# A change to a kernel

A Trainium2 kernel in raw Bass. Each change is traced through the code before it is run; then its result is given, and at the end why.

## The inputs

From the reference program:

~~~python
kernel_name = 'mk_cond_resid_d4_seqx_r8_7d1d31'
~~~

The reference program's inputs, by name, type and shape:

~~~text
x: float32 [32, 128, 128]
itok_B_0_7: int32 [32]
itok_B_0_2: int32 [32]
itok_B_0_6: int32 [32]
fside_BxSxS_0: float32 [32, 128, 128]
itok_B_0_5: int32 [32]
L0_cond_weight: float32 [8, 128, 128]
L0_cond_bias: float32 [8, 128]
L1_cond_wi: float32 [5, 128, 512]
L1_cond_wo: float32 [5, 512, 128]
L1_cond_swi: float32 [2, 128, 512]
L1_cond_swo: float32 [2, 512, 128]
L1_cond_g1: float32 [384, 128]
L1_cond_g2: float32 [128, 3]
L2_cond_down_w: float32 [8, 128, 128]
L2_cond_down_b: float32 [8, 128]
L2_cond_up_w: float32 [8, 128, 128]
L2_cond_up_b: float32 [8, 128]
L2_cond_ln_g: float32 [8, 128]
L2_cond_ln_b: float32 [8, 128]
L3_cond_braak_embed: float32 [6, 128]
~~~

## The kernel

This version passes the check below. Parts that the changes do not touch are left out, as marked.

~~~python
from contextlib import ExitStack
import concourse.bass as bass
from concourse import mybir
F32 = mybir.dt.float32
F32R = mybir.dt.float32r
I32 = mybir.dt.int32
ALU = mybir.AluOpType
ACT = mybir.ActivationFunctionType
AX = mybir.AxisListType
GB = 4
UNIT = [(0, 0), (0, 1), 0, (0, 2), (0, 3), 1, (1, 0), (1, 1), 2, (1, 2), (1, 3), 3]
UNITS = len(UNIT)
NSH = 8
EPS = 1e-5
RSQRT_MAGIC = float(0x5F3759DF)
NEWTON = 3
HEAD = 1
LN_STEPS = 3 + 3 * NEWTON
WARM = 8
WRAP_FIRST, WRAP_LAST = 2, 7
def after(eng, sem, count):
    if isinstance(count, int) and count <= 0:
        return
    eng.wait_ge(sem, count)
def is_shared(t):
    return isinstance(UNIT[t], tuple)
def shared_until(t):
    return sum(is_shared(u) for u in range(t + 1))
def step_of(n):
    return [u for u in range(UNITS) if is_shared(u)][n]
class Slot:
    def __init__(self, i, p, h, prep, mlp, prev, attn):
        self.i, self.p, self.h = i, p, h
        self.prep = prep
        self.mlp = mlp
        self.prev = prev
        self.attn = attn
class Part:
    def __init__(self, n, batches=range(GB), free=None, banks=None):
        self.n, self.batches, self.banks = n, batches, banks
        self.free = n - 1 if free is None else free
        self.small = slice(batches[0], batches[-1] + 1)
        self.cols = slice(batches[0] * 128, (batches[-1] + 1) * 128)
    def bank(self, piece):
        return self.banks[piece]
def run_slots(eng, body, before_slot=None, tail=None):
    for i, flags in ((-1, (1, 0, 0, 0)), (0, (1, 1, 0, 0)), (1, (1, 1, 1, 0))):
        if before_slot:
            before_slot(i)
        body(Slot(i, i % 2, i // 2, *flags))
    with eng.Fori(WRAP_FIRST // 2, (WRAP_LAST + 1) // 2) as pair:
        for p in range(2):
            body(Slot(pair * 2 + p, p, pair, 1, 1, 1, 1))
    tail()
def build(nc, x, id7, id2, id6, side, id5, w0, b0, wi, wo, swi, swo, g1, g2,
          down_w, down_b, up_w, up_b, ln_g, ln_b, embed, out):
    B, N, D = x.shape
    E, _, F = wi.shape
    P0, P2, P3 = w0.shape[0], down_w.shape[0], embed.shape[0]
    FC = F // D
    W = GB * N
    NG = B // GB
    RAW = F + FC * D
    assert N == D == 128 and W == 512 and FC == 4 and NG == 8
    with ExitStack() as ctx:
        def sb(name, shape, dt=F32):
            return ctx.enter_context(nc.sbuf_tensor(name, shape, dt))
        def sem(name):
            return ctx.enter_context(nc.semaphore(name))
# ... lines 70 to 77 left out
        ones = sb("ones", [128, 128])
# ... lines 79 to 95 left out
        keys = sb("keys", [128, 2, GB, 128])
# ... lines 97 to 118 left out
        var = sb("var", [128, GB])
        half = sb("half", [128, GB], I32)
        rstd = sb("rstd", [128, GB])
        nt = sb("nt", [128, 2, GB])
        yg = sb("yg", [128, W])
        x2nb = sb("x2nb", [128, W])
        x3 = sb("x3", [128, W])
        qT = sb("qT", [128, W])
        kT = sb("kT", [128, W])
        negmax = sb("negmax", [128, GB])
        probs = sb("probs", [128, W])
        psums = sb("psums", [128, GB])
        prec = sb("prec", [128, GB])
        pT = sb("pT", [128, W])
        o_sb = sb("o_sb", [128, W])
        hid_ps = [ctx.enter_context(nc.psum_tensor(f"hid_ps{n}", [128, W], F32)) for n in range(3)]
        acc_ps = [ctx.enter_context(nc.psum_tensor(f"acc_ps{n}", [128, W], F32)) for n in range(3)]
        misc = [ctx.enter_context(nc.psum_tensor(f"misc{n}", [128, W], F32)) for n in range(2)]
        GATE_BANKS = hid_ps[0], hid_ps[1]
        HALVES = [dict(X2N=b_[0], Z=b_[1], Y=b_[2], X3T=b_[0], QK=b_[1], PT=b_[2], PV=b_[0]) for b_ in (hid_ps, acc_ps)]
        LAST = [Part(NG + h, range(h * GB // 2, (h + 1) * GB // 2), NG - 1, HALVES[h]) for h in range(2)]
        ids_in = sem("ids_in")
        idrows_in = sem("idrows_in")
        w0_in = sem("w0_in")
        gates_in = sem("gates_in")
        lntab_in = sem("lntab_in")
        id7_in = sem("id7_in")
# ... lines 146 to 157 left out
        k_in = [sem("k_in0"), sem("k_in1")]
# ... lines 159 to 164 left out
        kt_done, xt_done, g1_done, x3t_done = sem("kt_done"), sem("xt_done"), sem("g1_done"), sem("x3t_done")
        g2_done, qk_done, l0_done, pt_done = sem("g2_done"), sem("qk_done"), sem("l0_done"), sem("pt_done")
# ... lines 167 to 169 left out
        kt_ready, xt_ready = sem("kt_ready"), sem("xt_ready")
# ... lines 171 to 176 left out
        o_ready, y_ready = sem("o_ready"), sem("y_ready")
        stats_ready, meanvar_ready = sem("stats_ready"), sem("meanvar_ready")
        ln_steps, yg_ready = sem("ln_steps"), sem("yg_ready")
# ... lines 180 to 184 left out
        def cols(t, b):
            return t[:, b * 128:(b + 1) * 128]
        @block.sync
        def _(sp):
            sp.sem_inc(stored, 16 * HEAD)
            def load_x(g, p):
                first = (g * GB) % B
                sp.dma_start(xin[:, p], x[bass.ds(first, GB)].rearrange("b n d -> n b d")).then_inc(x_in[p], 16)
            def load_w0(g):
                for b in range(GB):
                    who = sp.value_load(ids[0:1, 0, bass.ds((g * GB + b) % B, 1)], min_val=0, max_val=P0 - 1)
                    sp.dma_start(w0_sel[:, b, :], w0_table[:, bass.ds(who, 1), :]).then_inc(w0_sel_in, 16)
            def load_ids(n, t):
                sp.dma_start(ids[0:1, n, :], t.rearrange("(a b) -> a b", a=1)).then_inc(id7_in if n == 0 else ids_in, 16)
            def load_bias(n, ids_, bias, rows):
                sp.dma_start(ids_rows[0:rows, n, :], ids_.partition_broadcast(rows)).then_inc(idrows_in, 16)
                sp.dma_start(bias_rows[0:rows, n, :], bias).then_inc(idrows_in, 16)
            def load_stage(e):
                sp.dma_start(stage[:, e, 0:F], swi[e]).then_inc(stage_in[2 * e], 16)
                sp.dma_start(stage[:, e, F:RAW].rearrange("p (c d) -> p c d", c=FC),
                             swo[e].rearrange("(c p) d -> p c d", p=128)).then_inc(stage_in[2 * e + 1], 16)
# ... lines 206 to 229 left out
            def load_l2(i):
                who = [sp.value_load(ids[0:1, 2, bass.ds(i * GB + b, 1)], min_val=0, max_val=P2 - 1) for b in range(GB)]
                after(sp, y_done, i)
                for b in range(GB):
                    sp.dma_start(wd_sel[:, b, :], down_w[bass.ds(who[b], 1)].rearrange("s h k -> (s h) k")).then_inc(l2w_in, 16)
                for b in range(GB):
                    sp.dma_start(wu_sel[:, b, :], up_w[bass.ds(who[b], 1)].rearrange("s k h -> (s k) h")).then_inc(l2w_in, 16)
            def load_keys(i, p):
                after(sp, pv_done, i - 2 + HEAD)
                sp.dma_start(keys[:, 1 - p], side[bass.ds(i * GB - GB, GB)].rearrange("b n d -> n b d")).then_inc(k_in[1 - p], 16)
            def store(part, batch):
                sp.wait_ge(o_ready, part.n + HEAD)
                count = len(part.batches)
                sp.dma_start(out[bass.ds(batch, count)].rearrange("b n d -> n b d"),
                             o_sb[:, part.cols].rearrange("n (b d) -> n b d", b=count)).then_inc(stored, 16)
            def slot(s):
                i, p, h = s.i, s.p, s.h
                if s.mlp:
                    load_expert(i, 3)
                if s.prev:
                    load_keys(i, p)
                if s.prep:
                    after(sp, xt_done, i + 1)
                    load_x(i + 2, p)
                    load_expert(i + 1, 0)
                    after(sp, l0_done, i + 2)
                    load_w0(i + 2)
                    load_expert(i + 1, 1)
                    load_expert(i + 1, 2)
                if s.mlp:
                    load_l2(i)
                if s.attn:
                    store(Part(i - 1), i * GB - 2 * GB)
            def tail():
                load_keys(NG, NG % 2)
                store(Part(NG - 1), B - 2 * GB)
                for part in LAST:
                    store(part, B - GB + part.batches[0])
            run_slots(sp, slot, load_tables, tail)
            sp.wait_ge(x_in[0], 16 * (NG // 2 + 1))
            sp.wait_ge(x_in[1], 16 * (NG // 2 + 1))
            sp.wait_ge(w0_sel_in, 16 * GB * (NG + 1))
            for b in range(GB - 1):
                sp.wait_ge(esel_in[b], 32 * (NG + 1))
            sp.wait_ge(stored, 16 * (NG + 1 + HEAD))
        @block.tensor
        def _(pe):
            for s_ in (qk_done, x3t_done, pv_done,):
                pe.sem_inc(s_, HEAD)
            def transposes(bank, src, done):
                for b in range(GB):
                    mm = pe.transpose(cols(bank, b), src(b), ident[:, :])
                mm.then_inc(done, 1)
            def keep_warm(n):
                for _ in range(n):
                    pe.matmul(hid_ps[2][:, 0:128], ones[:, :], ones[:, :], start=True, stop=True)
            pe.wait_ge(consts, 3)
            keep_warm(6)
            pe.wait_ge(w0_in, 16)
            for half_ in range(2):
                transposes(acc_ps[half_], lambda b: w0_raw[:, half_ * GB + b, :], w0t_done)
            pe.wait_ge(idrows_in, 64)
            pe.wait_ge(onehot_ready, 1)
            for n, rows in enumerate((P0, P2)):
                mm = pe.matmul(hid_ps[0][:, n * B:(n + 1) * B], bias_rows[0:rows, n, :], onehot[0:rows, n, :],
                               start=True, stop=True)
            mm.then_inc(cols_done, 1)
            def hidden(k, s):
                i, p = s.i, s.p
                bank = hid_ps[k % 3]
                if k == 0:
                    pe.wait_ge(x1h_ready, i + 1)
# ... lines 302 to 317 left out
                else:
                    b = UNIT[k]
                    pe.wait_ge(esel_in[b], i * 32 + 32)
                    for c in range(FC):
                        mm = pe.matmul(cols(bank, c), cols(esel[:, b], c), cols(x1T[:, p], b), start=True, stop=True)
                mm.then_inc(hid_done, 1)
            def output(k, i):
                if is_shared(k):
                    e, c = UNIT[k]
                    n = shared_until(k)
                    pe.wait_ge(lo_ready, i * NSH + n)
                    h_hi, h_lo = hid_hi[:, (n - 1) % 4], hid_lo[:, (n - 1) % 4]
                    if isinstance(i, int) and i == 0 and c == 0:
                        pe.wait_ge(tab_lo, 2 * e + 2)
                        pe.wait_ge(w0tab_ready, 2)
                    if c == 0:
                        after(pe, acc_ready, i * 3 - 2 + e)
                    w_hi, w_lo = cols(shared[:, e, 0], FC + c), cols(shared[:, e, 1], FC + c)
                    pe.matmul(acc_ps[e][:, :], w_hi, h_hi, start=(c == 0), stop=False)
                    pe.matmul(acc_ps[e][:, :], w_lo, h_hi, start=False, stop=False)
                    mm = pe.matmul(acc_ps[e][:, :], w_hi, h_lo, start=False, stop=(c == FC - 1))
                else:
                    b = UNIT[k]
                    pe.wait_ge(hi_ready, i * UNITS + k + 1)
                    if b == 0:
                        after(pe, acc_ready, i * 3)
                    for c in range(FC):
                        mm = pe.matmul(cols(acc_ps[2], b), cols(esel[:, b], FC + c), cols(hid_f[:, b], c),
                                       start=(c == 0), stop=(c == FC - 1))
                mm.then_inc(out_done, 1)
            def gate1(i, q, bank):
                if isinstance(i, int) and i == 1:
                    pe.wait_ge(gates_in, 32)
                pe.wait_ge(acc_ready, i * 3)
                for n, a in enumerate((2, 0, 1)):
                    tok0 = acc_sb[:, q, a].rearrange("d (b n) -> d b n", b=GB)[:, :, 0]
                    mm = pe.matmul(bank[:, 0:GB], g1_sb[:, n, :], tok0, start=(n == 0), stop=(n == 2))
                mm.then_inc(g1_done, 1)
            def gate2(i, bank):
                pe.wait_ge(gprod_ready, i)
                mm = pe.matmul(bank[:, 0:GB * 3], ones[:, :], gprod[:, :, :].rearrange("j b k -> j (b k)"),
                               start=True, stop=True)
                mm.then_inc(g2_done, 1)
            def piece(t, s):
                i, p, h = s.i, s.p, s.h
                bank = misc[t % 2]
                if t == 0 and s.attn:
                    pe.wait_ge(k_in[p], h * 16)
                    after(pe, y_ready, i - 1)
                    transposes(bank, lambda b: keys[:, p, b, :], kt_done)
# ... lines 368 to 371 left out
                if t == 2 and s.prev:
                    if s.attn:
                        pe.wait_ge(kt_ready, i - 1)
                    gate1(i, 1 - p, bank)
                if t == 3 and s.prev:
# ... lines 377 to 379 left out
                if t == 4 and s.attn:
                    pe.wait_ge(x3_ready, i - 1 + HEAD)
                    if s.prev:
                        pe.wait_ge(gprod_ready, i)
                    else:
                        pe.wait_ge(kt_ready, i - 1)
                    transposes(bank, lambda b: cols(x3, b), x3t_done)
                if t == 5 and s.attn:
                    pe.wait_ge(qt_ready, i - 1)
                    pe.wait_ge(kt_ready, i - 1)
                    if s.prev:
                        pe.wait_ge(gsub_ready, i)
                    for b in range(GB):
                        mm = pe.matmul(cols(bank, b), cols(qT, b), cols(kT, b), start=True, stop=True)
                    mm.then_inc(qk_done, 1)
                if t == 6 and s.prep:
                    pe.wait_ge(xt_ready, i + 2)
                    if isinstance(i, int) and i == -1:
                        pe.wait_ge(w0_first_ready, 1)
                    after(pe, w0_sel_in, (i + 1) * (16 * GB))
# ... lines 400 to 403 left out
                    for b in range(GB):
                        mm = pe.matmul(cols(bank, b), w0_sel[:, b, :], cols(xT, b), start=True, stop=True)
                    mm.then_inc(l0_done, 1)
                if t == 7 and s.prev:
                    pe.wait_ge(mixed, i * 3)
# ... lines 409 to 411 left out
                if t == 8 and s.prev:
# ... lines 413 to 415 left out
                    for b in range(GB):
                        mm = pe.matmul(cols(bank, b), wd_sel[:, b, :], cols(x2T, b), start=True, stop=True)
                    mm.then_inc(z_done, 1)
                if t == 9 and s.attn:
                    pe.wait_ge(probs_ready, i - 1)
# ... lines 421 to 423 left out
                if t == 10 and s.prev:
                    pe.wait_ge(zt_ready, i)
                    for b in range(GB):
                        mm = pe.matmul(cols(bank, b), cols(zT, b), wu_sel[:, b, :], start=True, stop=True)
                    mm.then_inc(y_done, 1)
                if t == 11 and s.attn:
                    pe.wait_ge(pt_ready, i - 1)
                    for b in range(GB):
                        mm = pe.matmul(cols(bank, b), cols(pT, b), keys[:, p, b, :], start=True, stop=True)
                    mm.then_inc(pv_done, 1)
            def slot(s):
                for t in range(UNITS):
                    if s.mlp:
                        hidden(t, s)
                    if t >= 2 and s.mlp:
                        output(t - 2, s.i)
                    if t < 2 and s.prev:
                        output(t + UNITS - 2, s.i - 1)
                    piece(t, s)
            def warm_up(i):
                if i == 0:
                    keep_warm(WARM)
            def half_transposes(part, name, src, done):
                for b in part.batches:
                    mm = pe.transpose(cols(part.bank(name), b), cols(src, b), ident[:, :])
                mm.then_inc(done, 1)
            def half_products(part, name, left, right, done):
                for b in part.batches:
                    mm = pe.matmul(cols(part.bank(name), b), left(b), right(b), start=True, stop=True)
                mm.then_inc(done, 1)
            def half_l2_down(part):
                pe.wait_ge(mixed, part.n * 3)
                half_transposes(part, "X2N", x2T, x2n_done)
                pe.wait_ge(l2w_in, NG * (32 * GB))
                half_products(part, "Z", lambda b: wd_sel[:, b, :], lambda b: cols(x2T, b), z_done)
            def half_l2_up(part):
                pe.wait_ge(zt_ready, part.n)
                half_products(part, "Y", lambda b: cols(zT, b), lambda b: wu_sel[:, b, :], y_done)
            def half_x3t(part):
                pe.wait_ge(x3_ready, part.n + HEAD)
                half_transposes(part, "X3T", x3, x3t_done)
            def half_qk(part):
                pe.wait_ge(qt_ready, part.n)
                pe.wait_ge(kt_ready, NG)
                half_products(part, "QK", lambda b: cols(qT, b), lambda b: cols(kT, b), qk_done)
            def half_pt(part):
                pe.wait_ge(probs_ready, part.n)
                half_transposes(part, "PT", probs, pt_done)
            def half_pv(part):
                pe.wait_ge(pt_ready, part.n)
                half_products(part, "PV", lambda b: cols(pT, b), lambda b: keys[:, 1, b, :], pv_done)
            def tail():
                before, (first, second) = Slot(NG, 0, NG // 2, 0, 0, 0, 1), LAST
                output(UNITS - 2, NG - 1)
                piece(0, before)
                output(UNITS - 1, NG - 1)
                gate1(NG, 1, GATE_BANKS[0])
                gate2(NG, GATE_BANKS[1])
                piece(4, before)
                half_l2_down(first)
                piece(5, before)
                pe.wait_ge(k_in[1], (NG // 2) * 16)
                transposes(misc[0], lambda b: keys[:, 1, b, :], kt_done)
                half_l2_up(first)
                half_l2_down(second)
                half_l2_up(second)
                piece(9, before)
                piece(11, before)
                half_x3t(first)
                half_qk(first)
                half_x3t(second)
                half_pt(first)
                half_qk(second)
                half_pv(first)
                half_pt(second)
                half_pv(second)
            run_slots(pe, slot, warm_up, tail)
        @block.scalar
        def _(act):
            act.wait_ge(w0t_done, 1)
            act.activation(w0_table[:, 0:GB, :].rearrange("p s o -> p (s o)"), acc_ps[0][:, :], ACT.Copy).then_inc(w0tab_ready, 1)
            def table_hi(n):
                e, part = n // 2, slice(n % 2 * F, n % 2 * F + F)
                act.wait_ge(stage_in[n], 16)
                act.activation(shared[:, e, 0, part], stage[:, e, part], ACT.Copy).then_inc(tab_hi, 1)
            def acc_out(a, g, q):
                act.wait_ge(out_done, g * UNITS + (step_of(FC - 1) + 1, step_of(NSH - 1) + 1, UNITS)[a])
                if a == 0:
                    after(act, mixed, g * 3 - 3)
                act.activation(acc_sb[:, q, a], acc_ps[a][:, :], ACT.Copy).then_inc(acc_ready, 1)
            def gate_exp(i):
                act.wait_ge(gsub_ready, i)
                act.activation(gexp[:, :, :], gsub[:, :, :], ACT.Exp).then_inc(gexp_ready, 1)
            def keys_out(n):
                act.wait_ge(kt_done, n)
                after(act, qk_done, n - 1 + HEAD)
                act.activation(kT[:, :], misc[0][:, :], ACT.Copy).then_inc(kt_ready, 1)
            def probabilities(part, bank):
                act.wait_ge(negmax_ready, part.n)
                after(act, prec_ready, part.free + HEAD)
                for b in part.batches:
                    op = act.activation(cols(probs, b), cols(bank, b), ACT.Exp, bias=negmax[:, b:b + 1],
                                        accum_out=psums[:, b:b + 1])
                op.then_inc(probs_ready, 1)
            def x2n_out(part, bank):
                act.wait_ge(x2n_done, part.n)
                after(act, x2nb_ready, part.free)
                act.activation(x2n[:, part.cols], bank[:, part.cols], ACT.Copy).then_inc(x2n_ready, 1)
            def relu_z(part, bank):
                act.wait_ge(z_done, part.n)
                act.wait_ge(bd_sel_ready, part.free + 1)
                after(act, y_done, part.free)
                for b in part.batches:
                    op = act.activation(cols(zT, b), cols(bank, b), ACT.Relu, bias=bd_sel[:, b:b + 1])
                op.then_inc(zt_ready, 1)
            def pt_out(part, bank):
                act.wait_ge(pt_done, part.n)
                act.activation(pT[:, part.cols], bank[:, part.cols], ACT.Copy).then_inc(pt_ready, 1)
            def slot(s):
                i, p = s.i, s.p
                l2, l3 = Part(i), Part(i - 1)
                def relu_hi(k):
                    act.wait_ge(hid_done, i * UNITS + k + 1)
                    if is_shared(k):
                        n = shared_until(k) - 1
                        hidden = hid_hi[:, n % 4]
                        after(act, out_done, i * UNITS + step_of(n - 4) + 1 - (0 if n >= 4 else UNITS))
                    else:
                        hidden = hid_f[:, UNIT[k]]
                        after(act, out_done, (i - 1) * UNITS + k + 1)
                    act.activation(hidden, hid_ps[k % 3][:, :], ACT.Relu).then_inc(hi_ready, 1)
                for t in range(UNITS):
                    if t == 4 and s.prev:
                        gate_exp(i)
                    if s.mlp:
                        relu_hi(t)
                    if t == 0 and s.prev:
                        acc_out(1, i - 1, 1 - p)
                    if t == 0 and s.attn:
                        keys_out(i - 1)
                    if t == 1 and s.prev:
                        acc_out(2, i - 1, 1 - p)
                    if t == 1 and s.prep:
                        act.wait_ge(xt_done, i + 2)
                        after(act, x1_ready, i + 1)
                        act.activation(xT[:, :], misc[1][:, :], ACT.Copy).then_inc(xt_ready, 1)
                        if isinstance(i, int) and i == -1:
                            table_hi(0)
                    if t == 6 and s.mlp:
                        acc_out(0, i, p)
                    if t == 6 and s.attn:
                        probabilities(l3, misc[1])
                    if t == 7 and s.prev:
                        x2n_out(l2, misc[1])
                    if t == 8 and s.prep:
                        act.wait_ge(x1_ready, i + 2)
                        act.activation(x1h[:, 1 - p], x1T[:, 1 - p], ACT.Copy).then_inc(x1h_ready, 1)
                        if isinstance(i, int) and i == -1:
                            for n in range(1, 4):
                                table_hi(n)
                    if t == 8 and s.prev:
                        relu_z(l2, misc[0])
                    if t == 9 and s.attn:
                        pt_out(l3, misc[1])
            def tail():
                before, (first, second) = Part(NG - 1), LAST
                acc_out(1, NG - 1, 1)
                keys_out(NG - 1)
                acc_out(2, NG - 1, 1)
                gate_exp(NG)
                x2n_out(first, first.bank("X2N"))
                relu_z(first, first.bank("Z"))
                keys_out(NG)
                x2n_out(second, second.bank("X2N"))
                relu_z(second, second.bank("Z"))
                probabilities(before, misc[1])
                pt_out(before, misc[1])
                probabilities(first, first.bank("QK"))
                pt_out(first, first.bank("PT"))
                probabilities(second, second.bank("QK"))
                pt_out(second, second.bank("PT"))
            run_slots(act, slot, tail=tail)
        @block.vector
        def _(dve):
            for s_ in (o_ready, prec_ready, x3_ready):
                dve.sem_inc(s_, HEAD)
            dve.wait_ge(consts, 4)
            dve.tensor_copy(row_f[:, :], row_i[:, :]).then_inc(rowf_ready, 1)
# ... lines 612 to 620 left out
            dve.wait_ge(cols_done, 1)
            dve.tensor_copy(columns[:, :, :].rearrange("p n b -> p (n b)"), hid_ps[0][:, 0:2 * B]).then_inc(cols_ready, 1)
            def table_lo(n):
                e, part = n // 2, slice(n % 2 * F, n % 2 * F + F)
                dve.wait_ge(tab_hi, n + 1)
                dve.tensor_tensor(shared[:, e, 1, part], stage[:, e, part], shared[:, e, 0, part].bitcast(F32),
                                  ALU.subtract).then_inc(tab_lo, 1)
# ... lines 628 to 632 left out
            def per_batch(a):
                return a.unsqueeze(2).broadcast_to([128, GB, 3])
            def gate_products(i, bank):
                dve.wait_ge(g1_done, i)
                after(dve, g2_done, i - 1)
                dve.scalar_tensor_tensor(out=gprod[:, :, :], in0=per_batch(bank[:, 0:GB]), scalar=0.0,
                                         in1=g2_sb[:, :].unsqueeze(1).broadcast_to([128, GB, 3]),
                                         op0=ALU.max, op1=ALU.mult).then_inc(gprod_ready, 1)
            def gate_max(i, bank):
                dve.wait_ge(g2_done, i)
                logits = bank[:, 0:GB * 3].rearrange("p (b k) -> p b k", b=GB)
                dve.tensor_reduce(gmax[:, :], logits, AX.X, ALU.max).then_inc(gmax_ready, 1)
                dve.wait_ge(gmax_ready, i)
                dve.tensor_tensor(gsub[:, :, :], logits, per_batch(gmax[:, :]), ALU.subtract).then_inc(gsub_ready, 1)
            def gate_sum(i):
                dve.wait_ge(gexp_ready, i)
                dve.tensor_reduce(gsum[:, :], gexp[:, :, :], AX.X, ALU.add).then_inc(gate_steps, 1)
            def gate_reciprocal(i):
                dve.wait_ge(gate_steps, i * 3 - 2)
                dve.reciprocal(grec[:, :], gsum[:, :]).then_inc(gate_steps, 1)
            def gate_scale(i):
                dve.wait_ge(gate_steps, i * 3 - 1)
                dve.tensor_tensor(gate[:, :, :], gexp[:, :, :], per_batch(grec[:, :]), ALU.mult).then_inc(gate_steps, 1)
            def mix(part, p, n):
                if n == 0:
                    after(dve, z_done, part.free)
                else:
                    dve.wait_ge(mixed, part.n * 3 - 3 + n)
                src = x1T[:, p] if n == 0 else x2T[:, :]
                for b in part.batches:
                    op = dve.scalar_tensor_tensor(out=cols(x2T, b), in0=cols(acc_sb[:, p, (2, 0, 1)[n]], b),
                                                  scalar=gate[:, b, n:n + 1], in1=cols(src, b), op0=ALU.mult, op1=ALU.add)
                op.then_inc(mixed, 1)
            def y_sum(part, bank):
                dve.wait_ge(y_done, part.n)
                dve.wait_ge(x2b_ready, part.n)
                after(dve, yg_ready, part.free)
                dve.tensor_tensor(y[:, part.cols], bank[:, part.cols], x2b[:, part.cols], ALU.add).then_inc(y_ready, 1)
            def y_stats(part):
                dve.wait_ge(y_ready, part.n)
                after(dve, meanvar_ready, part.free)
                for b in part.batches:
                    op = dve.bn_stats(stats[:, b, :], cols(y, b))
                op.then_inc(stats_ready, 1)
            def y_meanvar(part):
                for b in part.batches:
                    op = dve.bn_aggr(meanvar[:, b, :], stats[:, b, :])
                op.then_inc(meanvar_ready, 1)
            def centered(part, b):
                op = dve.scalar_tensor_tensor(out=cols(yg, b), in0=cols(y, b), scalar=meanvar[:, b, 0:1],
                                              in1=g_sel[:, b, :], op0=ALU.subtract, op1=ALU.mult)
                if b == part.batches[-1]:
                    op.then_inc(yg_ready, 1)
            def ln_step(part, k):
                if k > 0:
                    dve.wait_ge(ln_steps, part.n * LN_STEPS - LN_STEPS + k)
                v, h, r = var[:, part.small], half[:, part.small], rstd[:, part.small]
                square, scaled = nt[:, 0, part.small], nt[:, 1, part.small]
                if k == 0:
                    op = dve.tensor_scalar(v, meanvar[:, part.small, 1], EPS, None, ALU.add)
                elif k == 1:
                    op = dve.tensor_scalar(h, v.bitcast(I32), 1, None, ALU.arith_shift_right)
                elif k == 2:
                    op = dve.tensor_scalar(r.bitcast(I32), h, -1.0, RSQRT_MAGIC, ALU.mult, ALU.add)
                elif k % 3 == 0:
                    op = dve.tensor_tensor(square, r, r, ALU.mult)
                elif k % 3 == 1:
                    op = dve.scalar_tensor_tensor(out=scaled, in0=square, scalar=-0.5, in1=v, op0=ALU.mult, op1=ALU.mult)
                else:
                    op = dve.scalar_tensor_tensor(out=r, in0=scaled, scalar=1.5, in1=r, op0=ALU.add, op1=ALU.mult)
                op.then_inc(ln_steps, 1)
            def newton(part, r):
                for k in range(3 * r + 3, 3 * r + 6):
                    ln_step(part, k)
            def x3_waits(part):
                dve.wait_ge(ln_steps, part.n * LN_STEPS)
                dve.wait_ge(yg_ready, part.n)
                dve.wait_ge(x2nb_ready, part.n)
                after(dve, x3t_done, part.free + HEAD)
                after(dve, o_ready, part.free + HEAD)
            def x3_batch(part, b):
                op = dve.scalar_tensor_tensor(out=cols(x3, b), in0=cols(yg, b), scalar=rstd[:, b:b + 1],
                                              in1=cols(x2nb, b), op0=ALU.mult, op1=ALU.add)
                if b == part.batches[-1]:
                    op.then_inc(x3_ready, 1)
            def queries(part, bank):
                dve.wait_ge(x3t_done, part.n + HEAD)
                dve.wait_ge(em_sel_ready, part.n)
                dve.tensor_tensor(qT[:, part.cols], bank[:, part.cols], em_sel[:, :, :].rearrange("p b n -> p (b n)")[:, part.cols],
                                  ALU.add).then_inc(qt_ready, 1)
            def maxima(part, bank):
                dve.wait_ge(qk_done, part.n + HEAD)
                dve.tensor_reduce(negmax[:, part.small], bank[:, part.cols].rearrange("p (b n) -> p b n", n=128), AX.X, ALU.max,
                                  negate=True).then_inc(negmax_ready, 1)
            def row_sums(part):
                dve.wait_ge(probs_ready, part.n)
                dve.reciprocal(prec[:, part.small], psums[:, part.small]).then_inc(prec_ready, 1)
            def result(part, bank):
                dve.wait_ge(pv_done, part.n + HEAD)
                dve.wait_ge(prec_ready, part.n + HEAD)
                after(dve, stored, part.free * 16 + 16 * HEAD)
                dve.wait_ge(x3_ready, part.n + HEAD)
                for b in part.batches:
                    op = dve.scalar_tensor_tensor(out=cols(o_sb, b), in0=cols(bank, b), scalar=prec[:, b:b + 1],
                                                  in1=cols(x3, b), op0=ALU.mult, op1=ALU.add)
                op.then_inc(o_ready, 1)
            def slot(s):
                i, p = s.i, s.p
                l2, l3 = Part(i), Part(i - 1)
                def relu_lo(k):
                    n = (shared_until(k) - 1) % 4
                    dve.wait_ge(hi_ready, i * UNITS + k + 1)
                    dve.scalar_tensor_tensor(out=hid_lo[:, n], in0=hid_ps[k % 3][:, :], scalar=0.0,
                                             in1=hid_hi[:, n].bitcast(F32), op0=ALU.max, op1=ALU.subtract).then_inc(lo_ready, 1)
                for t in range(UNITS):
# ... lines 748 to 751 left out
                    if t == 0 and s.attn:
                        newton(l3, 0)
                        newton(l3, 1)
                    if t == 1 and s.attn:
                        newton(l3, 2)
                        x3_waits(l3)
                        for b in l3.batches:
                            x3_batch(l3, b)
# ... lines 760 to 794 left out
                    if t == 10 and s.prev:
# ... lines 796 to 798 left out
                        relu_lo(t)
                        y_meanvar(l2)
                    if t == 11 and s.prev:
                        dve.wait_ge(g_sel_ready, i)
                        if s.attn:
                            dve.wait_ge(x3_ready, i - 1 + HEAD)
                        dve.wait_ge(meanvar_ready, i)
                        for b in range(GB):
                            if b < 3:
                                ln_step(l2, b)
                            centered(l2, b)
                    if t == 11 and s.attn:
                        result(l3, misc[1])
            def tail():
                before, (first, second) = Part(NG - 1), LAST
                newton(before, 0)
                gate_products(NG, GATE_BANKS[0])
                newton(before, 1)
                gate_max(NG, GATE_BANKS[1])
                newton(before, 2)
                gate_sum(NG)
                x3_waits(before)
                x3_batch(before, 0)
                gate_reciprocal(NG)
                x3_batch(before, 1)
                gate_scale(NG)
                x3_batch(before, 2)
                x3_batch(before, 3)
                dve.wait_ge(gate_steps, NG * 3)
                dve.wait_ge(acc_ready, NG * 3)
                for n in range(3):
                    mix(first, 1, n)
                queries(before, misc[0])
                for n in range(3):
                    mix(second, 1, n)
                maxima(before, misc[1])
                dve.wait_ge(g_sel_ready, NG)
                dve.wait_ge(x3_ready, NG - 1 + HEAD)
                y_sum(first, first.bank("Y"))
                y_stats(first)
                dve.wait_ge(stats_ready, first.n)
                y_meanvar(first)
                dve.wait_ge(meanvar_ready, first.n)
                ln_step(first, 0)
                centered(first, 0)
                ln_step(first, 1)
                centered(first, 1)
                ln_step(first, 2)
                y_sum(second, second.bank("Y"))
                newton(first, 0)
                y_stats(second)
                newton(first, 1)
                dve.wait_ge(stats_ready, second.n)
                y_meanvar(second)
                row_sums(before)
                newton(first, 2)
                result(before, misc[1])
                x3_waits(first)
                for b in first.batches:
                    x3_batch(first, b)
                dve.wait_ge(meanvar_ready, second.n)
                ln_step(second, 0)
                centered(second, 2)
                ln_step(second, 1)
                centered(second, 3)
                ln_step(second, 2)
                queries(first, first.bank("X3T"))
                newton(second, 0)
                newton(second, 1)
                maxima(first, first.bank("QK"))
                newton(second, 2)
                x3_waits(second)
                for b in second.batches:
                    x3_batch(second, b)
                queries(second, second.bank("X3T"))
                row_sums(first)
                maxima(second, second.bank("QK"))
                result(first, first.bank("PV"))
                row_sums(second)
                result(second, second.bank("PV"))
            run_slots(dve, slot, tail=tail)
        @block.gpsimd
        def _(pool):
            pool.memset(ones[:, :], 1.0).then_inc(consts, 1)
            pool.memset(ident[:, :], 0.0).then_inc(consts, 1)
            pool.wait_ge(consts, 2)
# ... lines 885 to 888 left out
            def bd_columns(i):
                after(pool, zt_ready, i - 1)
                pool.tensor_copy(bd_sel[:, :], columns[:, 1, bass.ds(i * GB - GB, GB)]).then_inc(bd_sel_ready, 1)
# ... lines 892 to 896 left out
            def g_rows(i, ln_g_):
                after(pool, yg_ready, i - 1)
                for b in range(GB):
                    op = pool.tensor_copy(g_sel[:, b, :], ln_g_[b])
                op.then_inc(g_sel_ready, 1)
            def x2_bias(part, up_b_):
                pool.wait_ge(x2n_ready, part.n)
                after(pool, y_ready, part.free)
                for b in part.batches:
                    op = pool.tensor_tensor(cols(x2b, b), cols(x2n, b), up_b_[b], ALU.add)
                op.then_inc(x2b_ready, 1)
            def x2_ln_bias(part, ln_b_):
                after(pool, x3_ready, part.free + HEAD)
                for b in part.batches:
                    op = pool.tensor_tensor(cols(x2nb, b), cols(x2n, b), ln_b_[b], ALU.add)
                op.then_inc(x2nb_ready, 1)
            def embeddings(part, embed_):
                after(pool, qt_ready, part.free)
                for b in part.batches:
                    op = pool.tensor_copy(em_sel[:, b, :], embed_[b])
                op.then_inc(em_sel_ready, 1)
            def slot(s):
                i, p = s.i, s.p
                l2 = Part(i)
                if s.prep:
                    after(pool, x1_ready, i + 1)
                    pool.tensor_copy(b0_sel[:, :], columns[:, 0, bass.ds((i * GB + GB) % B, GB)]).then_inc(b0_sel_ready, 1)
                if s.prev:
                    bd_columns(i)
                    if isinstance(i, int) and i == 1:
                        pool.wait_ge(ids_in, 48)
                        pool.wait_ge(lntab_in, 64)
                    up_b_, ln_g_, ln_b_, embed_ = table_rows(i)
                    g_rows(i, ln_g_)
                if s.prep and not (isinstance(i, int) and i == -1):
                    pool.wait_ge(x1h_ready, i + 2)
                    pool.tensor_tensor(x1l[:, 1 - p], x1T[:, 1 - p], x1h[:, 1 - p].bitcast(F32),
                                       ALU.subtract).then_inc(x1l_ready, 1)
                if s.prev:
                    x2_bias(l2, up_b_)
                    x2_ln_bias(l2, ln_b_)
                    embeddings(l2, embed_)
            def tail():
                first, second = LAST
                bd_columns(NG)
                up_b_, ln_g_, ln_b_, embed_ = table_rows(NG)
                g_rows(NG, ln_g_)
                x2_bias(first, up_b_)
                x2_bias(second, up_b_)
                x2_ln_bias(first, ln_b_)
                x2_ln_bias(second, ln_b_)
                embeddings(first, embed_)
                embeddings(second, embed_)
            run_slots(pool, slot, tail=tail)
_INS = ["x", "itok_B_0_7", "itok_B_0_2", "itok_B_0_6", "fside_BxSxS_0", "itok_B_0_5",
# ... lines 952 to 954 left out
def kernel(**inputs):
# ... lines 956 to 961 left out
    for name in _INS:
        a = _np.ascontiguousarray(inputs[name])
        arrays[f"in_{name}_dram"] = a
        args.append(nc.dram_tensor(f"in_{name}_dram", a.shape, _mybir.dt.from_np(a.dtype), kind="ExternalInput").ap())
    shape = inputs["x"].shape
    args.append(nc.dram_tensor("out_0_dram", shape, _mybir.dt.float32, kind="ExternalOutput").ap())
# ... lines 968 to 971 left out
~~~

## The check

Each version is built for the chip and then run in the instruction-level simulator with its race detector on. The run must end, and the outputs must be finite and agree with the reference within bounds. A version can fail by a data race, a semaphore race, a deadlock, NaN or inf, wrong values, a read of memory that it has not written, or a refusal by the build. The simulator fills memory that was never written with NaN and refuses most reads of bytes that still belong to an earlier tile.

## Change 1, to the kernel above

~~~diff
--- before.py
+++ after.py
@@ -124,7 +124,7 @@
         x2nb = sb("x2nb", [128, W])
         x3 = sb("x3", [128, W])
         qT = sb("qT", [128, W])
-        kT = sb("kT", [128, W])
+        kT = sb("kT", [128, 2, W])
         negmax = sb("negmax", [128, GB])
         probs = sb("probs", [128, W])
         psums = sb("psums", [128, GB])
@@ -280,9 +280,9 @@
                 for b in range(GB):
                     mm = pe.transpose(cols(bank, b), src(b), ident[:, :])
                 mm.then_inc(done, 1)
-            def keep_warm(n):
+            def keep_warm(n, bank=hid_ps[2]):
                 for _ in range(n):
-                    pe.matmul(hid_ps[2][:, 0:128], ones[:, :], ones[:, :], start=True, stop=True)
+                    pe.matmul(bank[:, 0:128], ones[:, :], ones[:, :], start=True, stop=True)
             pe.wait_ge(consts, 3)
             keep_warm(6)
             pe.wait_ge(w0_in, 16)
@@ -390,7 +390,7 @@
                     if s.prev:
                         pe.wait_ge(gsub_ready, i)
                     for b in range(GB):
-                        mm = pe.matmul(cols(bank, b), cols(qT, b), cols(kT, b), start=True, stop=True)
+                        mm = pe.matmul(cols(bank, b), cols(qT, b), cols(kT[:, p], b), start=True, stop=True)
                     mm.then_inc(qk_done, 1)
                 if t == 6 and s.prep:
                     pe.wait_ge(xt_ready, i + 2)
@@ -465,7 +465,7 @@
             def half_qk(part):
                 pe.wait_ge(qt_ready, part.n)
                 pe.wait_ge(kt_ready, NG)
-                half_products(part, "QK", lambda b: cols(qT, b), lambda b: cols(kT, b), qk_done)
+                half_products(part, "QK", lambda b: cols(qT, b), lambda b: cols(kT[:, 1], b), qk_done)
             def half_pt(part):
                 pe.wait_ge(probs_ready, part.n)
                 half_transposes(part, "PT", probs, pt_done)
@@ -477,25 +477,39 @@
                 output(UNITS - 2, NG - 1)
                 piece(0, before)
                 output(UNITS - 1, NG - 1)
+                keep_warm(4)
                 gate1(NG, 1, GATE_BANKS[0])
+                keep_warm(4)
                 gate2(NG, GATE_BANKS[1])
+                keep_warm(3)
+                pe.wait_ge(k_in[1], (NG // 2) * 16)
+                pe.wait_ge(o_ready, NG - 2 + HEAD)
+                transposes(misc[1], lambda b: keys[:, 1, b, :], kt_done)
+                keep_warm(8)
+                half_l2_down(first)
                 piece(4, before)
-                half_l2_down(first)
-                piece(5, before)
-                pe.wait_ge(k_in[1], (NG // 2) * 16)
-                transposes(misc[0], lambda b: keys[:, 1, b, :], kt_done)
+                keep_warm(4)
                 half_l2_up(first)
                 half_l2_down(second)
+                pe.wait_ge(kt_ready, NG)
+                piece(5, before)
                 half_l2_up(second)
+                keep_warm(10)
                 piece(9, before)
+                keep_warm(4)
                 piece(11, before)
+                keep_warm(4)
                 half_x3t(first)
+                keep_warm(4)
                 half_qk(first)
+                keep_warm(4)
                 half_x3t(second)
                 half_pt(first)
                 half_qk(second)
                 half_pv(first)
+                keep_warm(2)
                 half_pt(second)
+                keep_warm(4)
                 half_pv(second)
             run_slots(pe, slot, warm_up, tail)
         @block.scalar
@@ -514,10 +528,9 @@
             def gate_exp(i):
                 act.wait_ge(gsub_ready, i)
                 act.activation(gexp[:, :, :], gsub[:, :, :], ACT.Exp).then_inc(gexp_ready, 1)
-            def keys_out(n):
+            def keys_out(n, q, bank):
                 act.wait_ge(kt_done, n)
-                after(act, qk_done, n - 1 + HEAD)
-                act.activation(kT[:, :], misc[0][:, :], ACT.Copy).then_inc(kt_ready, 1)
+                act.activation(kT[:, q], bank[:, :], ACT.Copy).then_inc(kt_ready, 1)
             def probabilities(part, bank):
                 act.wait_ge(negmax_ready, part.n)
                 after(act, prec_ready, part.free + HEAD)
@@ -560,7 +573,8 @@
                     if t == 0 and s.prev:
                         acc_out(1, i - 1, 1 - p)
                     if t == 0 and s.attn:
-                        keys_out(i - 1)
+                        after(act, qk_done, i - 2 + HEAD)
+                        keys_out(i - 1, p, misc[0])
                     if t == 1 and s.prev:
                         acc_out(2, i - 1, 1 - p)
                     if t == 1 and s.prep:
@@ -588,12 +602,12 @@
             def tail():
                 before, (first, second) = Part(NG - 1), LAST
                 acc_out(1, NG - 1, 1)
-                keys_out(NG - 1)
+                keys_out(NG - 1, 0, misc[0])
                 acc_out(2, NG - 1, 1)
                 gate_exp(NG)
+                keys_out(NG, 1, misc[1])
                 x2n_out(first, first.bank("X2N"))
                 relu_z(first, first.bank("Z"))
-                keys_out(NG)
                 x2n_out(second, second.bank("X2N"))
                 relu_z(second, second.bank("Z"))
                 probabilities(before, misc[1])
@@ -812,26 +826,26 @@
             def tail():
                 before, (first, second) = Part(NG - 1), LAST
                 newton(before, 0)
+                newton(before, 1)
                 gate_products(NG, GATE_BANKS[0])
-                newton(before, 1)
+                newton(before, 2)
                 gate_max(NG, GATE_BANKS[1])
-                newton(before, 2)
-                gate_sum(NG)
                 x3_waits(before)
                 x3_batch(before, 0)
+                x3_batch(before, 1)
+                gate_sum(NG)
                 gate_reciprocal(NG)
-                x3_batch(before, 1)
                 gate_scale(NG)
-                x3_batch(before, 2)
-                x3_batch(before, 3)
                 dve.wait_ge(gate_steps, NG * 3)
                 dve.wait_ge(acc_ready, NG * 3)
-                for n in range(3):
-                    mix(first, 1, n)
-                queries(before, misc[0])
+                mix(first, 1, 0)
+                x3_batch(before, 2)
+                mix(first, 1, 1)
+                x3_batch(before, 3)
+                mix(first, 1, 2)
                 for n in range(3):
                     mix(second, 1, n)
-                maxima(before, misc[1])
+                queries(before, misc[0])
                 dve.wait_ge(g_sel_ready, NG)
                 dve.wait_ge(x3_ready, NG - 1 + HEAD)
                 y_sum(first, first.bank("Y"))
@@ -844,15 +858,14 @@
                 ln_step(first, 1)
                 centered(first, 1)
                 ln_step(first, 2)
+                maxima(before, misc[1])
+                newton(first, 0)
                 y_sum(second, second.bank("Y"))
-                newton(first, 0)
+                newton(first, 1)
                 y_stats(second)
-                newton(first, 1)
+                newton(first, 2)
                 dve.wait_ge(stats_ready, second.n)
                 y_meanvar(second)
-                row_sums(before)
-                newton(first, 2)
-                result(before, misc[1])
                 x3_waits(first)
                 for b in first.batches:
                     x3_batch(first, b)
@@ -862,11 +875,13 @@
                 ln_step(second, 1)
                 centered(second, 3)
                 ln_step(second, 2)
+                newton(second, 0)
                 queries(first, first.bank("X3T"))
-                newton(second, 0)
                 newton(second, 1)
+                row_sums(before)
+                result(before, misc[1])
+                newton(second, 2)
                 maxima(first, first.bank("QK"))
-                newton(second, 2)
                 x3_waits(second)
                 for b in second.batches:
                     x3_batch(second, b)
~~~

### Trace

1. The hunks, in order.
 - `kT` becomes `[128, 2, W]`: 2 KiB more per partition.
 - `keep_warm` gains `bank=hid_ps[2]`; it writes columns 0:128.
 - `piece(5)` reads `kT[:, p]`; `half_qk` reads `kT[:, 1]`.
 - PE tail: many `keep_warm` calls, all on the default bank. The last key transposes go to `misc[1]` and move up, with waits on `k_in[1]` and `o_ready`. `half_l2_down(first)` precedes `piece(4)`. A wait on `kt_ready` precedes `piece(5)`, which moves behind `half_l2_down(second)`.
 - ACT: `keys_out(n, q, bank)`; its `qk_done` wait moves into the slot, and the tail calls lose it. `keys_out(NG, 1, misc[1])` moves up.
 - DVE tail: Newton steps, `x3_batch`, `mix`, `queries(before)` and `maxima(before)` are reordered. `row_sums(before)` and `result(before)` move behind `x3_waits(first)` and `queries(first)`.

2. Does the doubled `kT` keep its parity? Slot i transposes `keys[:, p]`, and ACT copies to `kT[:, p]`, read by `piece(5)` with the same p. At i = 2 that is half 0, at i = 3 half 1, at i = 7 half 1. The tail's `before = Slot(NG, 0, ...)` uses half 0, filled by `keys_out(NG - 1, 0, misc[0])`. `half_qk` uses half 1, filled by `keys_out(NG, 1, misc[1])`, behind `pe.wait_ge(kt_ready, NG)`. Every read has a named writer.

3. Is the dropped `qk_done` wait needed in the tail? Half 0 was last read by the QK products of slot 6, half 1 by those of slot 7. Both precede on PE the transposes whose `kt_done` ACT awaits. The Trainium skill's page on the TensorE says matmuls start and complete in program order, so `act.wait_ge(kt_done, n)` covers both overwrites. In a slot, `qk_done >= i - 2 + HEAD` equals the old `n - 1 + HEAD` with n = i - 1.

4. Is `misc[1]` free for the moved transposes? Its last user in slot 7 is `piece(11)`, PV of part 6, read by `result(l3, misc[1])`. That read raises `o_ready` to 6 + 1 = 7, and PE waits for `NG - 2 + HEAD` = 7. The next writer of `misc[1]` is `piece(5)`, behind `kt_ready >= 8`, after ACT's copy. Both directions are closed.

5. Can the early PE and ACT waits stall? `kt_done` reaches 7 from `piece(0)` and 8 from the moved transposes. ACT reaches `keys_out(NG, ...)` after `gate_exp(NG)`, whose `gsub_ready` needs gate2, already issued. PE reaches `half_l2_down(first)` needing `mixed >= 24`. DVE gives that after `x3_batch(before, 3)` and the third mix, without needing `piece(4)`. Then `piece(4)` has x3, `queries(before)` has `x3t_done`, and `piece(5)` has `qt_ready >= 7`. No cycle there.

6. Does `keep_warm` destroy live PSUM? `HALVES[0]` puts Y and PT in `hid_ps[2]`, and the first half covers columns 0:256, so batch 0 lies under the warm-up product.
 - The calls before `half_l2_up(first)` follow `output(UNITS - 1, NG - 1)`, which waits for `hi_ready` of unit 11, the last reader of that bank.
 - `keep_warm(10)` follows `half_l2_up(second)`. The live value is Y of the first half, read by `y_sum(first, first.bank("Y"))`. The intervening PE waits are `mixed >= 27`, `l2w_in`, `kt_ready >= 8`, `qt_ready >= 7` and `zt_ready >= 9`.

7. Does any of those waits imply that `y_sum(first)` has read? `mixed` 27 and `qt_ready` 7 come from DVE instructions ahead of it. `zt_ready` 9 comes from `relu_z(second)`, which needs `z_done`, `bd_sel_ready` 8 and `y_done >= 7`; `x2n_out(second)` needs `x2nb_ready >= 7`. None needs `y_ready` 8. The warm-up write and the DVE read are therefore unordered: a race on `hid_ps[2][:, 0:128]`. On likely timing the read comes early, since DVE needs only `y_done` 8 and `x2b_ready` 8, while PE must first await ACT's second relu.

8. The later warm-ups: `keep_warm(4)` after `half_x3t(first)` follows `x3_ready >= 9`, so Y is read by then. `keep_warm(2)` follows `half_pv(first)`, which waits `pt_ready >= 8`, after ACT has read PT. Those close.

9. DVE tail by hand. After `mix(second, ...)` come `queries(before)`, `y_sum(first)` and the first statistics. `maxima(before)` has its QK from `piece(5)`, which PE issues before `half_l2_up(second)`, so `y_sum(second)` can follow. Then `newton(first, 2)`, `y_meanvar(second)`, `x3_waits(first)`. Its last line is `after(dve, o_ready, part.free + HEAD)`. `LAST` gives `free` = NG - 1 = 7, so it waits for `o_ready >= 8`.

10. Who raises `o_ready` to 8? The start gives 1. `result(l3, ...)` runs in slots 2 to 7 for parts 1 to 6, six increments: 7. The eighth is `result(before, misc[1])`, now after `x3_waits(first)`, `queries(first)` and `newton(second, 1)` on the same DVE stream. The only incrementers are that initial `dve.sem_inc` and `result` itself. The old order had `result(before)` just ahead of `x3_waits(first)`, so the wait was met; now DVE waits on its own later instruction.

11. Could another line break the wait? `after` skips only an integer count of zero or less; 8 is a real wait. `x3_waits` and `result` are printed in full and untouched by the diff. The wait is also meaningful: `result(before)` reads x3 as `in1`, which `x3_batch(first, b)` would overwrite. PE then stops at `half_x3t(first)` for `x3_ready >= 9`, and SP at `store(Part(NG - 1), ...)`.

12. The left-out lines of `piece` and `slot` add no `o_ready` increment in the printed tail. The added 2 KiB for `kT` is small.

13. Two faults stand. The deadlock on `o_ready >= 8` is certain on every schedule. The unordered `keep_warm(10)` write against `y_sum(first)` comes earlier in program time, but the actual read probably precedes it, so its report depends on how and when the detector reports. The certain fault ranks first: the run is forecast to hang in the DVE tail, with the race the main alternative.

Verdict before the run: it deadlocks (chance of passing: 2 in 100).

### Result

The version failed with a data race.

~~~text
PsumBankConflict: PSUM bank conflict (core 0): PE WRITE(hid_ps2) and the earlier DVE READ(hid_ps2) both use PSUM bank 2, partitions 0-31, and nothing orders them: the earlier instruction is DVE instruction #505 and engine PE is only synchronized with DVE instructions through #504.
Prior Instruction I-3176 : DVE TensorTensor wait:S[yg_ready]>=7 out=[dt.float32@y_set:[[512, 128], [1, 256]]] in=[dt.float32@hid_ps2_set:[[512, 128], [1, 256]], dt.float32@x2b_set:[[512, 128], [1, 256]]] op=AluOpType.add  update:S[y_ready]++1
Current Instruction I-2080 :  PE Matmult out=[dt.float32@hid_ps2_set:[[512, 128], [1, 128]]] in=[dt.float32@ones_set:[[128, 128], [1, 128]], dt.float32@ones_set:[[128, 128], [1, 128]]] start_tensor_calc=True stop_tensor_calc=True tile_size=(128, 128) tile_position=(0, 0) 
~~~

## Trying a fix

Steps 6 and 7 found this race: `keep_warm(10)` is PE's I-2080, writing `hid_ps2`; `y_sum(first)` is DVE's I-3176, #505, beyond PE's #504. One repair is a free bank, `hid_ps[1]`, and `result(before)` ahead of `x3_waits(first)` for step 10's deadlock.

~~~diff
--- before.py
+++ after.py
@@ -495,5 +495,5 @@
                 piece(5, before)
                 half_l2_up(second)
-                keep_warm(10)
+                keep_warm(10, hid_ps[1])
                 piece(9, before)
                 keep_warm(4)
@@ -867,4 +867,6 @@
                 dve.wait_ge(stats_ready, second.n)
                 y_meanvar(second)
+                row_sums(before)
+                result(before, misc[1])
                 x3_waits(first)
                 for b in first.batches:
@@ -879,6 +881,4 @@
                 queries(first, first.bank("X3T"))
                 newton(second, 1)
-                row_sums(before)
-                result(before, misc[1])
                 newton(second, 2)
                 maxima(first, first.bank("QK"))
~~~

`hid_ps[1]` last held Z of the first half; PE awaited `zt_ready` 8, so ACT has read it, and QK of the first half comes later on PE. Later warm-ups on `hid_ps[2]` follow `probs_ready` 7, raised through `maxima(before)`, behind `y_sum(first)`. `result(before)` raises `o_ready` to 8 before the wait, and its `pv_done` 8 needs only earlier DVE work. No space is added; an unseen ordering in a left-out line is the remaining risk. Chance of passing: 88 in 100.

The patched version passed the check.

The pass confirms that the two edits together clear the report and let the run end; neither was run alone, and the patched version was not run on a chip. Moving `keep_warm(10, hid_ps[1])` cures the race and keeps every warm-up call. Against the hang, `row_sums(before)` and `result(before, misc[1])` again precede `x3_waits(first)`, which gives up the change's later place for them. A free bank was one way and not a need: `keep_warm(10)` placed behind `piece(9, before)`, and so behind its wait for `probs_ready >= 7`, would also follow the Y read. That version was not run.

## Why change 1 failed

The rule comes from the message: a PE write and a DVE read of one PSUM bank and quadrant must be ordered. Before the change nothing on PE wrote `hid_ps[2]` between Y of the first half and `half_pt(first)`, whose wait for `probs_ready` of part 8 follows the Y read.

The second rule: an engine must not wait for a count that only its own later instruction supplies. Before the change `result(before, misc[1])` stood just ahead of `x3_waits(first)`.

A chip is exposed too. The Trainium skill's PSUM page says a TensorE write against a VectorE read on one bank and quadrant raises `PSUM_COLLISION` and corrupts reads when they overlap; a late read would also find ones-products in Y. Overlap on a chip is not run.

The trace in hindsight. Steps 6 and 7 reached the reported pair; step 13 ranked it second: "The certain fault ranks first". It assumed that a likely early read makes a race merely possible, though step 7 had found no ordering on any schedule.

The printed order decides the ranking. Before `x3_waits(first)`, DVE runs `y_sum(second)`, which waits for `y_done >= 9` from `half_l2_up(second)`. `keep_warm(10)` is next on PE with no wait, so DVE's stall cannot hold it back. The checker met the race before the machine could stop.

The hang of steps 9 to 11 follows from the code. It was never shown by a run: the race ended the first one, and the patched version mends both faults at once. Step 8 also left several later warm-up calls unvisited; `probs_ready >= 7` in `piece(9)` orders them after the Y read, and `pt_ready >= 8` in `half_pv(first)` orders the one behind `half_pt(second)` after the PT read as well, which is why they could stay on `hid_ps[2]`.

To carry over. When dummy matmuls are added to a tail that reuses PSUM banks, check at each call that a wait already passed on PE follows the bank's last read. When a race and a hang are both found, check whether the stalled engine must pass the racing point's predecessors first, and count an unordered pair as a fault even if its likely timing is harmless.
